# A change to a kernel

A Trainium2 kernel in raw Bass for eight cores. Each change is traced through the code before it is run; then its result is given, and at the end why.

## The inputs

From the reference program:

~~~python
kernel_name = 'mk_macaron_d2_jaxref_r8_b60e42'
~~~

The reference program's inputs, by name, type and shape, before any split over the cores:

~~~text
L0_attn_x: float32 [16, 256, 128]
L0_attn_w_qkv: float32 [6, 128, 384]
L0_attn_w_out: float32 [6, 128, 128]
L0_attn_b_out: float32 [6, 128]
L0_attn_gamma: float32 [6, 128]
L0_attn_beta: float32 [6, 128]
L0_ffn_gate_w: float32 [8, 128]
L0_ffn_w_gate: float32 [8, 64, 128]
L0_ffn_w_up: float32 [8, 64, 128]
L0_ffn_w_down: float32 [8, 128, 64]
L1_attn_W_in: float32 [128, 512]
L1_attn_conv_k: float32 [4, 1, 256]
L1_attn_conv_b: float32 [256]
L1_attn_W_xproj: float32 [256, 48]
L1_attn_W_dt: float32 [16, 256]
L1_attn_b_dt: float32 [256]
L1_attn_A_log: float32 [256, 16]
L1_attn_D: float32 [256]
L1_attn_W_out: float32 [256, 128]
L1_ffn_wqkv: float32 [2, 128, 1536]
L1_ffn_q_scale: float32 [2, 64]
L1_ffn_k_scale: float32 [2, 64]
L1_ffn_wo: float32 [2, 512, 128]
L1_ffn_ln_g: float32 [2, 128]
L1_ffn_ln_b: float32 [2, 128]
L1_ffn_w1: float32 [2, 128, 682]
L1_ffn_b1: float32 [2, 682]
L1_ffn_w2: float32 [2, 341, 128]
L1_ffn_b2: float32 [2, 128]
~~~

## The kernel

This version passes the check below. Parts that the changes do not touch are left out, as marked.

~~~python
from contextlib import ExitStack
import numpy as np
import concourse.bass as bass
from concourse import mybir
FP32 = mybir.dt.float32
BF16 = mybir.dt.bfloat16
ALU = mybir.AluOpType
ACT = mybir.ActivationFunctionType
AX = mybir.AxisListType
P = 128
CORES = 8
BATCH, SEQ_LEN, DIM = 16, 256, 128
SEQS = BATCH // CORES
# ... lines 14 to 32 left out
    def sem(self, name):
        kind = name.split("_")[0]
        if kind not in self.sems:
            self.sems[kind], self.sem_stacks[kind] = {}, self.stack.enter_context(ExitStack())
        if name not in self.sems[kind]:
            self.sems[kind][name] = self.sem_stacks[kind].enter_context(self.nc.semaphore(name))
        return self.sems[kind][name]
# ... lines 40 to 74 left out
def place(k):
    nc = k.nc
    k.psum = k.stack.enter_context(nc.psum_tensor("psum", [P, 8, 512], FP32))
# ... lines 78 to 85 left out
    k.rot_cos = k.sbuf("rot_cos", [P, layers * (SEQ_LEN // P), 2, HEAD_DIM])
    k.rot_sin = k.sbuf("rot_sin", [P, layers * (SEQ_LEN // P), 2, HEAD_DIM])
# ... lines 88 to 90 left out
    k.ident, k.loc_wa, k.loc_wf = k.const["ident"], k.const["loc_wa"], k.const["loc_wf"]
# ... lines 92 to 108 left out
def prepare_tables(k, pool, piece, pieces):
# ... lines 110 to 112 left out
    if piece < layers:
        for tab, const, by in ((k.rot_cos, "loc_cos", "loc_scale"), (k.rot_sin, "loc_sin", "loc_scale_swapped")):
            nc.gpsimd.tensor_tensor(tab[:, T * piece:T * (piece + 1)], k.const[const],
                                    k.const[by][:, piece:piece + 1].broadcast_to([P, T, 2, HEAD_DIM]), ALU.mult)
    if piece == 1:
        nc.gpsimd.tensor_copy(k.loc_mask[:], k.const["loc_mask"])
        nc.gpsimd.tensor_copy(k.loc_ident[:], k.ident)
        pool.wait_ge(k.pack_loaded["ssm"], 16)
    if piece >= layers:
        size = 2 * SSM_STATE // (pieces - layers)
        rows = slice((piece - layers) * size, (piece - layers + 1) * size)
        nc.gpsimd.tensor_copy(k.ssm_pick[:, rows, :], k.const["ssm_pick"][:, rows].unsqueeze(2).broadcast_to([P, size, P]))
def keep_warm(k, pe, out, times):
    for _ in range(times):
        k.nc.tensor.matmul(out[:, 0:P], k.ident[:], k.ident[:], start=True, stop=True)
# ... lines 128 to 143 left out
        last = k.nc.vector.bn_stats(b.stats[:, j, :], tile(j))
# ... lines 145 to 148 left out
        last = k.nc.vector.bn_aggr(b.mv[:, j, :], b.stats[:, j, :])
# ... lines 150 to 155 left out
def norm_apply(k, dve, b, t, out, tile, done):
    dve.wait_ge(b.rstd_ready, t + 1)
    for j in range(b.tiles):
        last = k.nc.vector.tensor_scalar(out(j), tile(j), b.mv[:, j, 0:1], b.rstd[:, j:j + 1],
                                         ALU.subtract, ALU.mult)
    last.then_inc(*done)
def moe_stage(k, name, opening=False, follow=None):
    nc, psum, x = k.nc, k.psum, k.x
# ... lines 164 to 167 left out
    W = GT * P
    C = MOE_CHUNKS
    with ExitStack() as mem:
        def sb(n, shape, dtype=FP32):
            return k.sbuf(f"{name}_{n}", shape, dtype, mem)
# ... lines 173 to 190 left out
        hid = sb("hid", [P, 2, W])
# ... lines 192 to 210 left out
        def bank(u): return psum[:, 3 + u, 0:W]
        def onehot_bank(u): return psum[0:EXPERTS, 3 + u, W:2 * W]
        def gate_ps(s): return psum[:, 5 + s, 0:W]
        def up_ps(s): return psum[:, 5 + s, W:2 * W]
        MASK = psum[:, 7, 0:W]
        def tiles(ap, t):
            return ap[:, bass.ts(t, GT), :]
        def transpose_h(pe, t, u):
            pe.wait_ge(h_ready, t + 1)
            for j in range(GT):
                last = nc.tensor.transpose(bank(u)[:, j * P:(j + 1) * P], h[:, u, j, :], k.ident[:])
# ... lines 222 to 228 left out
        def transpose_scaled(pe, t, u):
            pe.wait_ge(hs_ready, t + 1)
            for j in range(GT):
                nc.tensor.transpose(bank(u)[:, j * P:(j + 1) * P], hs[:, u, j, :], k.ident[:])
            for j in range(GT):
                last = nc.tensor.transpose(onehot_bank(u)[:, j * P:(j + 1) * P],
                                           onehot[:, u, j, :], k.ident[:])
# ... lines 236 to 246 left out
        def down(pe, t, u, c):
            pe.wait_ge(hid_ready, C * t + c + 1)
            for j in range(GT):
                last = nc.tensor.matmul(bank(u)[:, j * P:(j + 1) * P], hid[:, c % 2, j * P:(j + 1) * P],
# ... lines 251 to 264 left out
        def normalize(dve, t, u):
            dve.wait_ge(rstd_ready, t + 1)
            for j in range(GT):
                last = nc.vector.tensor_scalar(h[:, u, j, :], x[:, bass.ts(GT * t + j, 1), :], mv[:, u, j, 0:1],
                                               rstd[:, u, j:j + 1], ALU.subtract, ALU.mult)
            last.then_inc(h_ready, 1)
        def choose(dve, t, u):
# ... lines 272 to 275 left out
            nc.vector.tensor_tensor(is_top[:, u], logits,
                                    top[:, u, :].unsqueeze(2).broadcast_to([P, GT, EXPERTS]),
                                    ALU.is_equal).then_inc(front[u], 1)
            dve.wait_ge(front[u], 3)
            nc.vector.tensor_tensor(ranked[:, u], is_top[:, u], rank[:], ALU.mult).then_inc(front[u], 1)
# ... lines 281 to 283 left out
            nc.vector.tensor_tensor(onehot[:, u], ranked[:, u],
                                    first[:, u, :].unsqueeze(2).broadcast_to([P, GT, EXPERTS]), ALU.is_equal)
            dve.wait_ge(tanh_ready, t + 1)
            nc.vector.tensor_scalar(rw[:, u, :], tanh[:, u, :], 0.5, 0.5, ALU.mult, ALU.add).then_inc(front[u], 1)
            dve.wait_ge(front[u], 6)
            for j in range(GT):
                last = nc.vector.tensor_scalar(hs[:, u, j, :], h[:, u, j, :], rw[:, u, j:j + 1], None, ALU.mult)
            last.then_inc(hs_ready, 1)
        def hidden(dve, t, u, c):
            s = c % 2
            dve.wait_ge(silu_ready, C * t + c + 1)
            nc.vector.tensor_tensor(su[:, s, :], silu[:, s, :], up_ps(s), ALU.mult).then_inc(su_ready, 1)
            dve.wait_ge(su_ready, C * t + c + 1)
            dve.wait_ge(mask_in_psum, C * t + c + 1)
            nc.vector.tensor_tensor(hid[:, s, :], su[:, s, :], MASK, ALU.mult).then_inc(hid_ready, 1)
        def add_result(dve, t, u):
            dve.wait_ge(out_ready, t + 1)
            nc.vector.scalar_tensor_tensor(tiles(x, t), bank(u).rearrange("p (j f) -> p j f", f=DIM), 0.5,
                                           tiles(x, t), ALU.mult, ALU.add).then_inc(x_done, 1)
        def copy_hT(act, t, u):
            act.wait_ge(hT_in_psum, t + 1)
            nc.scalar.activation(hT[:, u, :], bank(u), ACT.Copy).then_inc(hT_ready, 1)
# ... lines 306 to 308 left out
        def copy_hsT(act, t, u):
            act.wait_ge(hsT_in_psum, t + 1)
            nc.scalar.activation(hsT[:, u, :], bank(u), ACT.Copy)
            nc.scalar.activation(maskT[:, u, :], onehot_bank(u), ACT.Copy).then_inc(hsT_ready, 1)
# ... lines 313 to 409 left out
def linear_attention_stage(k, name="lin"):
    nc, psum, x, y = k.nc, k.psum, k.x, k.y
# ... lines 412 to 414 left out
    with ExitStack() as mem:
        def sb(n, shape):
            return k.sbuf(f"{name}_{n}", shape, FP32, mem)
# ... lines 418 to 430 left out
        def sem(n):
            return k.sem(f"{name}_{n}")
# ... lines 433 to 444 left out
        def part(s, bank, at, n): return psum[:, 4 * s + bank, at:at + n]
# ... lines 446 to 452 left out
        def unit(l, s): return SEQS * l + s
# ... lines 454 to 457 left out
        def transpose_h(pe, l, s):
            pe.wait_ge(h_ready, unit(l, s) + 1)
            for j in range(T):
                last = nc.tensor.transpose(hT_ps(s)[:, tile(j)], h[:, s, j, :], k.ident[:])
# ... lines 462 to 501 left out
        def inverse_q(dve, l, s):
            dve.wait_ge(exp_q_ready, unit(l, s) + 1)
            nc.vector.reciprocal(inv_q[:, s, :], sum_q[:, s, :]).then_inc(inv_q_ready, 1)
        def inverse_k(dve, l, s):
            dve.wait_ge(exp_k_ready, unit(l, s) + 1)
            nc.vector.reciprocal(inv_k[:, s, :], sum_k[:, s, :]).then_inc(inv_k_ready, 1)
        def scale_WO(dve, l, s):
            dve.wait_ge(inv_q_ready, unit(l, s) + 1)
            nc.vector.tensor_scalar(WO[:, s, :], W_out(l), inv_q[:, s, :], None, ALU.mult).then_inc(WO_ready, 1)
        def scale_q(dve, l, s):
            dve.wait_ge(qo_in_psum, unit(l, s) + 1)
            dve.wait_ge(inv_k_ready, unit(l, s) + 1)
            for j in range(T):
                last = nc.vector.tensor_scalar(qo[:, s, j, :], qo_ps(s)[:, tile(j)], inv_k[:, s, j:j + 1], None, ALU.mult)
# ... lines 516 to 535 left out
        def copy_vT(act, l, s):
            act.wait_ge(v_in_psum, unit(l, s) + 1)
            nc.scalar.activation(vT[:, s, :], v_ps(s), ACT.Copy).then_inc(vT_ready, 1)
        def copy_G(act, l, s):
            act.wait_ge(G_in_psum, unit(l, s) + 1)
            nc.scalar.activation(G[:, s, :], G_ps(s), ACT.Copy).then_inc(G_ready, 1)
        def add_bias(pool, l, s):
            settle(pool, h_ready, unit(l, s) + 1)
            rows = y[:, rows_of(s), :]
            nc.gpsimd.tensor_tensor(rows, rows, bias[:, l:l + 1, :].broadcast_to([P, T, DIM]), ALU.add).then_inc(bias_added, 1)
# ... lines 546 to 624 left out
def state_space(k, name, mem):
    nc, psum, x = k.nc, k.psum, k.x
    GT = SEQ_LEN // P
    GROUPS = TILES // GT
    W = GT * P
    GS = W // SEQ_LEN
    C = SSM_INNER // P
# ... lines 632 to 639 left out
    def sb(n, shape, dtype=FP32):
        return k.sbuf(f"{name}_{n}", shape, dtype, mem)
# ... lines 642 to 690 left out
    FA, FB = psum[:, 0, 0:W], psum[:, 1, 0:W]
    def b_bank(n): return psum[:, 4 + n % 2, 0:W]
    C_BANK = psum[:, 6, 0:W]
    DRIVE_BANK = psum[:, 2, 0:C * W].rearrange("p (c w) -> p c w", c=C)
    WARM_BANK = psum[:, 3, :]
# ... lines 696 to 698 left out
    def y_bank(c): return psum[:, 7, c * W:(c + 1) * W]
# ... lines 700 to 702 left out
    def pe_front(pe, n, t, u):
        if n == 3:
            pe.wait_ge(h_ready, t + 1)
            for j in range(GT):
                last = nc.tensor.transpose(FB[:, j * P:(j + 1) * P], h[:, j, :], k.ident[:])
# ... lines 708 to 744 left out
    def accumulate(pe, t, n, before):
# ... lines 746 to 748 left out
        for c in range(C):
            last = nc.tensor.matmul(y_bank(c), k.ident[:], read[:, n % DEPTH, c, :],
# ... lines 751 to 781 left out
    def dve_front(dve, n, t, u):
# ... lines 783 to 788 left out
        if 5 <= n < 5 + SSM_TAPS:
# ... lines 790 to 792 left out
            for c in range(C):
                src = padded[:, c, :, tap:tap + SEQ_LEN]
                if tap == 0:
                    nc.vector.tensor_scalar(conv[:, c], src, taps[:, c, 0:1], conv_b[:, c:c + 1],
                                            ALU.mult, ALU.add).then_inc(conv_steps, 1)
                else:
                    dve.wait_ge(conv_steps, C * SSM_TAPS * t + C * (tap - 1) + c + 1)
                    nc.vector.scalar_tensor_tensor(conv[:, c], src, taps[:, c, tap:tap + 1], conv[:, c],
                                                   ALU.mult, ALU.add).then_inc(conv_steps, 1)
# ... lines 802 to 811 left out
        if n == 13:
# ... lines 813 to 815 left out
            nc.vector.tensor_tensor(dtu[:, u], dt[:, u], u_act[:, u], ALU.mult).then_inc(dtu_ready, 1)
    def dve_gate(dve, t, u):
        dve.wait_ge(y_added, DEPTH + N * (t + 1))
        for c in range(C):
            last = nc.vector.scalar_tensor_tensor(gated[:, c, :], u_act[:, u, c, :], skip[:, c:c + 1],
                                                  y_bank(c), ALU.mult, ALU.add)
        last.then_inc(y_left, 1)
    def pool_gate(pool, t, u):
        settle(pool, y_left, t + 1)
        nc.gpsimd.tensor_tensor(gated[:], gated[:], z_act[:, u], ALU.mult).then_inc(gated_ready, 1)
# ... lines 826 to 829 left out
    def dve_drive(dve, t, u, n):
# ... lines 831 to 835 left out
        nc.vector.tensor_tensor(drive_of(t, n), dtu[:, u],
                                psum[:, 4 + n % 2:5 + n % 2, 0:W].broadcast_to([P, C, W]), ALU.mult).then_inc(drive_ready, 1)
    def dve_scan(dve, t, n):
# ... lines 839 to 842 left out
        nc.vector.tensor_tensor_scan(state[:, n % DEPTH].rearrange("p c w -> p (c w)"),
                                     decay[:, n % DEPTH].rearrange("p s l -> p (s l)"),
                                     drive_of(t, n).rearrange("p c w -> p (c w)"), 0.0, ALU.mult, ALU.add)\
# ... lines 846 to 863 left out
    def act_front(act, n, t, u):
        if n == 4:
            act.wait_ge(hT_in_psum, t + 1)
            nc.scalar.activation(hT[:], FB, ACT.Copy).then_inc(hT_ready, 1)
        if n == 5:
            act.wait_ge(padding_zero, 1)
            act.wait_ge(xin_in_psum, t + 1)
            for c, bank in enumerate((FA, FB)):
                last = nc.scalar.activation(padded[:, c, :, PAD:PAD + SEQ_LEN],
                                            bank.rearrange("p (q l) -> p q l", l=SEQ_LEN), ACT.Copy)
# ... lines 874 to 880 left out
        if n == 10:
            act.wait_ge(xdbl_in_psum, t + 1)
            nc.scalar.activation(dt_low[:], FA[0:SSM_RANK, :], ACT.Copy)
            nc.scalar.activation(bc[0:64, u, :], FA[0:64, :], ACT.Copy).then_inc(low_ready, 1)
# ... lines 885 to 903 left out
    def act_work(act, t, u, nxt, prev, follow):
        for n in range(N):
            act.wait_ge(c_in_psum, N * t + n + 1)
            act.wait_ge(read_ready, N * t + n + 1)
            nc.scalar.activation(c_row[:, n % DEPTH, :], C_BANK, ACT.Copy).then_inc(c_ready, 1)
# ... lines 909 to 918 left out
    def pool_work(pool, t, u, nxt, prev, follow):
        for n in range(N):
# ... lines 921 to 924 left out
            nc.gpsimd.tensor_tensor(read[:, s], state[:, s],
                                    c_row[:, s:s + 1, :].broadcast_to([P, C, W]), ALU.mult).then_inc(read_ready, 1)
# ... lines 927 to 934 left out
    def prepare_dve(dve):
        nc.vector.memset(padded[:], 0.0).then_inc(padding_zero, 1)
        dve.wait_ge(A_exp_ready, 1)
        nc.vector.tensor_scalar(A[:], A[:], -1.0, None, ALU.mult).then_inc(A_ready, 1)
# ... lines 939 to 941 left out
    def main(follow):
        nonlocal decay, drive, state, c_row, read, gated
        with ExitStack() as work:
            def sb(n, shape):
                return k.sbuf(f"{name}_{n}", shape, FP32, work)
# ... lines 947 to 999 left out
HEADS, HEAD_DIM, WINDOW = 8, 64, 64
INNER = HEADS * HEAD_DIM
# ... lines 1002 to 1004 left out
def local_attention(k, name, mem):
    nc, psum, x, y = k.nc, k.psum, k.x, k.y
    T = SEQ_LEN // P
    LAYERS = k.shapes["loc_wa"][1]
    HP = HEADS // 2
    HALF = HP // 2
    STEPS = 4
    QK = 2 * INNER
    C = HID_CHUNKS
# ... lines 1014 to 1021 left out
    def sb(n, shape, dtype=FP32):
        return k.sbuf(f"{name}_{n}", shape, dtype, mem)
# ... lines 1024 to 1031 left out
    v = sb("v", [P, SEQS, T, INNER])
    v_mid = sb("v_mid", [P, SEQS, INNER])
    outer = [NormBuffers(k, f"{name}_outer{s}", f"loc_outer{s}", T, mem) for s in range(SEQS)]
    def sem(n):
        return k.sem(f"loc_{n}")
    edge_zero, x_done = sem("edge_zero"), sem("x_done")
    y_for_attn, y_for_ffn = sem("y_for_attn"), sem("y_for_ffn")
    hT_in_psum, hT_ready = sem("hT_in_psum"), sem("hT_ready")
    v_in_psum, v_ready = sem("v_in_psum"), sem("v_ready")
    def q_and_k(what):
        return sem(f"q_{what}"), sem(f"k_{what}")
    qk_in_psum, square_ready, by_sin_ready = q_and_k("in_psum"), q_and_k("square_ready"), q_and_k("by_sin_ready")
    ss_ready, inv_norm_ready = q_and_k("ss_ready"), q_and_k("inv_norm_ready")
    sum_ready, rot_ready = q_and_k("sum_ready"), q_and_k("rot_ready")
# ... lines 1046 to 1052 stand in the diff
    fhT_in_psum, fhT_ready = sem("fhT_in_psum"), sem("fhT_ready")
    up_done, gelu_ready, hid_ready = sem("up_done"), sem("gelu_ready"), sem("hid_ready")
    ffn_in_psum, bias_added = sem("ffn_in_psum"), sem("bias_added")
    HT = psum[:, 3, 0:SEQ_LEN]
    def qk_bank(j, b): return psum[:, 2 * j + b, :]
    def v_bank(j): return psum[:, j, :]
# ... lines 1059 to 1064 stand in the diff
    def a_ps(s, c): return f_half(s, (2, 3, 1)[c], 0)
    def g_ps(s, c): return f_half(s, (2, 3, 1)[c], 1)
    def unit(l, s): return SEQS * l + s
    def rows_of(s): return slice(T * s, T * (s + 1))
    def after(eng, sem, value):
        if value > 0:
            eng.wait_ge(sem, value)
    def transpose_rows(pe, l, s):
        pe.wait_ge(y_for_attn, unit(l, s) + 1)
        for b in range(2):
            after(pe, qkT_ready[b], T * unit(l, s))
        for j in range(T):
            last = nc.tensor.transpose(HT[:, j * P:(j + 1) * P], y[:, T * s + j, :], k.ident[:])
        last.then_inc(hT_in_psum, 1)
# ... lines 1079 to 1086 left out
    def transpose_qk(pe, l, s, j, b):
# ... lines 1088 to 1093 left out
        for c in range(HP):
            last = nc.tensor.transpose(qkT_bank(j, b)[:, c * P:(c + 1) * P],
                                       qk[:, j, b * INNER + c * P:b * INNER + (c + 1) * P], k.ident[:])
        last.then_inc(qkT_in_psum[b], 1)
    def scores(pe, l, s, half):
        n = unit(l, s)
        if half == 0:
# ... lines 1101 to 1104 left out
            after(pe, oT_ready, 2 * n - 1)
            after(pe, y_for_ffn, n)
        else:
            after(pe, oT_ready, 2 * n)
            after(pe, prob_T_ready, STEPS * n)
        for e in range(2):
            nc.tensor.matmul(score_bank(2 * half + e), ident_bf[:], mask[:], start=True, stop=False, skip_group_check=True)
        W = WINDOW
        blocks = ((slice(0, P), slice(0, P), 0, slice(0, P)),
                  (slice(0, P), slice(P, P + W), 1, slice(P, P + W)),
                  (slice(0, W), slice(P + W, 2 * P), 1, slice(W, P)),
                  (slice(W, P), slice(P + W, 2 * P), 1, slice(P + W, 2 * P)))
        for c in range(HALF):
            for rows, cols, j, keys in blocks:
                for e in range(2):
                    d = slice(HEAD_DIM * e, HEAD_DIM * (e + 1))
                    last = nc.tensor.matmul(score_bank(2 * half + e)[rows, 2 * c * P + cols.start:2 * c * P + cols.stop],
                                            qT[d, s, HALF * half + c, j * P + rows.start:j * P + rows.stop],
                                            kT[d, s, HALF * half + c, keys],
# ... lines 1124 to 1130 stand in the diff
    def weighted(pe, l, s, half):
        n = unit(l, s)
        pe.wait_ge(v_ready, T * (n + 1))
        pe.wait_ge(prob_T_ready, STEPS * n + 2 * half + 2)
        for c in range(HALF):
            for cols, values in ((slice(0, P), v[:, s, 0]), (slice(P, P + WINDOW), v_mid[:, s]),
                                 (slice(P + WINDOW, 2 * P), v[:, s, 1])):
                for e in range(2):
                    head = 2 * (HALF * half + c) + e
                    last = nc.tensor.matmul(
                        o_bank(half)[HEAD_DIM * e:HEAD_DIM * (e + 1), c * SEQ_LEN + cols.start:c * SEQ_LEN + cols.stop],
# ... lines 1142 to 1147 stand in the diff
            for c in range(HP):
                last = nc.tensor.matmul(ATTN[:, j * P:(j + 1) * P], oT[:, c, j * P:(j + 1) * P], w_o(l)[:, c, :],
                                        start=(c == 0), stop=(c == HP - 1))
        last.then_inc(attn_in_psum, 1)
    def shift_rows(pe, l, s):
        pe.wait_ge(y_for_ffn, unit(l, s) + 1)
        if s == 0:
            for b in range(2):
                pe.wait_ge(qkT_ready[b], T * (unit(l, 1) + 1))
        nc.tensor.matmul(shifted_ps(s), shift[:], y[:, rows_of(s), DIM // 2:DIM], start=True, stop=False,
                         skip_group_check=True)
        nc.tensor.matmul(shifted_ps(s)[:, 1:T, :], carry[:], y[:, T * s:T * (s + 1) - 1, DIM // 2:DIM],
                         start=False, stop=True, skip_group_check=True).then_inc(shifted_in_psum, 1)
    def transpose_normed(pe, l, s):
        pe.wait_ge(fh_ready, unit(l, s) + 1)
        for j in range(T):
            last = nc.tensor.transpose(f_half(s, 1, 0)[:, j * P:(j + 1) * P], fh[:, s, j, :], k.ident[:])
        last.then_inc(fhT_in_psum, 1)
    def up(pe, l, s, c):
        pe.wait_ge(fhT_ready, unit(l, s) + 1)
        nc.tensor.matmul(g_ps(s, c), w_1(l)[:, C + c, :], fhT[:, s, :], start=True, stop=True)
        nc.tensor.matmul(a_ps(s, c), w_1(l)[:, c, :], fhT[:, s, :], start=True, stop=True).then_inc(up_done, 1)
    def down(pe, l, s, c):
        pe.wait_ge(hid_ready, C * unit(l, s) + c + 1)
        for j in range(T):
            last = nc.tensor.matmul(f_half(s, 0, 1)[:, j * P:(j + 1) * P], hid[:, s, c, j * P:(j + 1) * P],
# ... lines 1174 to 1177 left out
    def by_head(ap):
        return ap.rearrange("p (h d) -> p h d", d=HEAD_DIM)
    def table(tab, l, j, b, cols):
        return tab[:, T * l + j, b:b + 1, cols].broadcast_to([P, HEADS, cols.stop - cols.start])
    def rotate(dve, l, s, j, b):
        i = T * unit(l, s) + j
        H = HEAD_DIM // 2
        lo, hi = slice(0, H), slice(H, HEAD_DIM)
# ... lines 1186 to 1188 left out
        nc.vector.tensor_tensor(by_head(qk[:, j, b * INNER:(b + 1) * INNER]), raw,
                                table(rot_cos, l, j, b, slice(0, HEAD_DIM)), ALU.mult)
        nc.vector.tensor_tensor(out[:, :, lo], raw[:, :, hi], table(rot_sin, l, j, b, lo), ALU.mult)
        nc.vector.tensor_tensor(out[:, :, hi], raw[:, :, lo], table(rot_sin, l, j, b, hi), ALU.mult)\
# ... lines 1193 to 1197 left out
        dve.wait_ge(square_ready[b], i + 1)
        nc.vector.tensor_reduce(ss[:, s, j, of(b)], by_head(square[:, j, b * INNER:(b + 1) * INNER]), AX.X, ALU.add)\
          .then_inc(ss_ready[b], 1)
    def unit_norm(dve, l, s, j, b):
        i = T * unit(l, s) + j
        dve.wait_ge(sum_ready[b], i + 1)
        dve.wait_ge(inv_norm_ready[b], i + 1)
        half = by_head(qk[:, j])[:, of(b)]
        nc.vector.scalar_tensor_tensor(half, inv_norm[:, s, j, of(b)].unsqueeze(2).broadcast_to([P, HEADS, HEAD_DIM]),
                                       INV_NORM_MAX, half, ALU.min, ALU.mult).then_inc(rot_ready[b], 1)
    def by_row(ap):
        return ap.rearrange("p (g c) -> p g c", c=P)
    def row_tops(dve, l, s, a):
# ... lines 1211 to 1224 stand in the diff
        nc.vector.tensor_tensor(rows, ATTN.rearrange("p (j f) -> p j f", f=DIM), rows, ALU.add).then_inc(y_for_ffn, 1)
    def ffn_statistics(dve, l, s):
        n = unit(l, s)
        dve.wait_ge(shifted_in_psum, n + 1)
        for j in range(T):
            nc.vector.bn_stats(f_stats[:, s, j, 0:6], y[:, T * s + j, 0:DIM // 2])
            last = nc.vector.bn_stats(f_stats[:, s, j, 6:12], shifted_ps(s)[:, j, :])
        last.then_inc(f_stats_done, 1)
        settle(dve, f_stats_done, n + 1)
        for j in range(T):
            last = nc.vector.bn_aggr(f_mv[:, s, j, :], f_stats[:, s, j, :])
        last.then_inc(f_mean_done, 1)
        dve.wait_ge(f_mean_done, n + 1)
        nc.vector.tensor_scalar(f_var[:, s, :], f_mv[:, s, :, 1], EPS, None, ALU.add).then_inc(f_var_ready, 1)
    def ffn_normalize(dve, l, s):
        dve.wait_ge(f_rstd_ready, unit(l, s) + 1)
        for j in range(T):
            for h, src in ((0, y[:, T * s + j, 0:DIM // 2]), (1, shifted_ps(s)[:, j, :])):
                last = nc.vector.tensor_scalar(fh[:, s, j, h * DIM // 2:(h + 1) * DIM // 2], src, f_mv[:, s, j, 0:1],
                                               f_rstd[:, s, j:j + 1], ALU.subtract, ALU.mult)
        last.then_inc(fh_ready, 1)
    def ffn_affine(dve, l, s):
        dve.wait_ge(fhT_in_psum, unit(l, s) + 1)
        nc.vector.tensor_scalar(fhT[:, s, :], f_half(s, 1, 0), ln_g[:, l:l + 1], ln_b[:, l:l + 1],
                                ALU.mult, ALU.add).then_inc(fhT_ready, 1)
    def hidden(dve, l, s, c):
        dve.wait_ge(gelu_ready, C * unit(l, s) + c + 1)
        nc.vector.scalar_tensor_tensor(hid[:, s, c, :], a_ps(s, c), b1[:, 2 * C * l + c:2 * C * l + c + 1],
                                       gelu[:, s, c, :], ALU.add, ALU.mult).then_inc(hid_ready, 1)
# ... lines 1254 to 1259 left out
    def shifted_copy(dst, src, done):
        H = DIM // 2
        nc.scalar.activation(dst[0:H, :], src[0:H, :], ACT.Copy).then_inc(done, 1)
        nc.scalar.activation(dst[H:DIM, 1:SEQ_LEN], src[H:DIM, 0:SEQ_LEN - 1], ACT.Copy).then_inc(done, 1)
# ... lines 1264 to 1270 left out
    def copy_v(act, l, s, j):
        act.wait_ge(v_in_psum, T * unit(l, s) + j + 1)
        half = slice(WINDOW, P) if j == 0 else slice(0, WINDOW)
        nc.scalar.activation(v_mid[half, s, :], v_bank(j)[half, :], ACT.Copy)
        nc.scalar.activation(v[:, s, j, :], v_bank(j), ACT.Copy).then_inc(v_ready, 1)
    def copy_qkT(act, l, s, j, b):
        act.wait_ge(qkT_in_psum[b], T * unit(l, s) + j + 1)
        nc.scalar.activation((qT, kT)[b][:, s, :, j * P:(j + 1) * P],
                             qkT_bank(j, b).rearrange("p (c n) -> p c n", n=P), ACT.Copy).then_inc(qkT_ready[b], 1)
    def exponential(act, l, s, a):
        act.wait_ge(top_ready, STEPS * unit(l, s) + a + 1)
        for g in range(STEPS):
            cols = slice(g * P, (g + 1) * P)
            last = nc.scalar.activation(prob[:, a, cols], score_bank(a)[:, cols], ACT.Exp,
                                        bias=neg_top[:, a, g:g + 1], accum_out=total[:, a, g:g + 1])
        last.then_inc(exp_ready, 1)
# ... lines 1287 to 1297 stand in the diff
        nc.scalar.activation(gelu[:, s, c, :], g_ps(s, c), ACT.Gelu, bias=b1[:, i:i + 1]).then_inc(gelu_ready, 1)
    def add_sin(pool, l, s, j, b):
        i = T * unit(l, s) + j
        settle(pool, by_sin_ready[b], i + 1)
        half = slice(b * INNER, (b + 1) * INNER)
        nc.gpsimd.tensor_tensor(qk[:, j, half], qk[:, j, half], by_sin[:, j, half], ALU.add)\
          .then_inc(sum_ready[b], 1)
    def inverse_norms(pool, l, s, j, b):
        pool.wait_ge(ss_ready[b], T * unit(l, s) + j + 1)
        nc.gpsimd.tensor_tensor(inv_norm[:, s, j, of(b)], ss[:, s, j, of(b)], k.neg_half[:, 0:HEADS], ALU.pow)\
          .then_inc(inv_norm_ready[b], 1)
    def ffn_rstd(pool, l, s):
        pool.wait_ge(f_var_ready, unit(l, s) + 1)
        nc.gpsimd.tensor_tensor(f_rstd[:, s, :], f_var[:, s, :], k.neg_half[:, 0:T], ALU.pow).then_inc(f_rstd_ready, 1)
    def add_bias(pool, l, s):
        settle(pool, fh_ready, unit(l, s) + 1)
        rows = y[:, rows_of(s), :]
        nc.gpsimd.tensor_tensor(rows, rows, b2[:, l:l + 1, :].broadcast_to([P, T, DIM]), ALU.add).then_inc(bias_added, 1)
# ... lines 1316 to 1321 left out
    def finish(dve, s):
        dve.wait_ge(y_for_attn, SEQS * LAYERS + s + 1)
        nc.vector.scalar_tensor_tensor(x[:, rows_of(s), :], y[:, rows_of(s), :], 0.5, x[:, rows_of(s), :],
                                       ALU.mult, ALU.add).then_inc(x_done, 1)
# ... lines 1326 to 1367 left out
            copy_v(act, 0, 0, n - 14)
        if n in (16, 17):
            for j in range(T):
                copy_qkT(act, 0, 0, j, (QUERIES, KEYS)[n - 16])
    def begin_pool(pool, n):
        if n == 6:
            norm_rstd(k, pool, outer[0], 0)
        if n in (11, 12):
            add_sin(pool, 0, 0, n - 11, KEYS)
            inverse_norms(pool, 0, 0, n - 11, QUERIES)
        if n in (13, 14):
            add_sin(pool, 0, 0, n - 13, QUERIES)
        if n == 15:
# ... lines 1381 to 1396 stand in the diff
            f_rstd = sb("f_rstd", [P, SEQS, T])
            fh = sb("fh", [P, SEQS, T, DIM])
            fhT = sb("fhT", [P, SEQS, SEQ_LEN])
            gelu = sb("gelu", [P, SEQS, C, SEQ_LEN])
            hid = sb("hid", [P, SEQS, C, SEQ_LEN])
            with nc.Block() as block:
                @block.tensor
                def _(pe):
                    for l in range(LAYERS):
                        more = l + 1 < LAYERS
                        scores(pe, l, 0, 0)
                        transpose_rows(pe, l, 1)
                        project(pe, l, 1, 0, KEYS)
                        scores(pe, l, 0, 1)
                        project(pe, l, 1, 0, QUERIES)
                        project(pe, l, 1, 1, QUERIES)
                        transpose_prob(pe, l, 0, 0)
                        transpose_prob(pe, l, 0, 1)
# ... lines 1415 to 1424 stand in the diff
                        attention_out(pe, l, 0)
                        transpose_qk(pe, l, 1, 1, QUERIES)
                        shift_rows(pe, l, 0)
                        scores(pe, l, 1, 0)
                        scores(pe, l, 1, 1)
                        transpose_normed(pe, l, 0)
                        transpose_prob(pe, l, 1, 0)
                        up(pe, l, 0, 0)
                        up(pe, l, 0, 1)
                        up(pe, l, 0, 2)
                        transpose_prob(pe, l, 1, 1)
                        transpose_prob(pe, l, 1, 2)
                        transpose_prob(pe, l, 1, 3)
# ... lines 1438 to 1449 stand in the diff
                            follow.pe(pe, 4)
                        attention_out(pe, l, 1)
                        if more:
                            project(pe, l + 1, 0, 0, QUERIES)
                        if not more:
                            keep_warm(k, pe, psum[:, 3, :], WARM["tail_out"])
                        shift_rows(pe, l, 1)
                        if not more and follow:
                            follow.pe(pe, 6)
                        if more:
                            project(pe, l + 1, 0, 1, QUERIES)
                            project(pe, l + 1, 0, 1, KEYS)
                        if not more:
                            keep_warm(k, pe, psum[:, 3, :], WARM["tail_normed"])
                        transpose_normed(pe, l, 1)
                        if more:
                            project_v(pe, l + 1, 0, 1)
                            keep_warm(k, pe, psum[:, 7, :], WARM["loc_normed1"])
# ... lines 1468 to 1471 left out
                        if not more:
                            keep_warm(k, pe, psum[:, 3, :], WARM["tail_up"])
# ... lines 1474 to 1482 left out
                        down(pe, l, 1, 1)
                        if more:
                            transpose_qk(pe, l + 1, 0, 0, QUERIES)
                            transpose_qk(pe, l + 1, 0, 1, QUERIES)
                        down(pe, l, 1, 2)
                @block.vector
                def _(dve):
                    outer_statistics(dve, 1)
                    outer_apply(dve, 1)
                    if follow:
                        follow.prepare_dve(dve)
                    for l in range(LAYERS):
                        more = l + 1 < LAYERS
# ... lines 1496 to 1534 stand in the diff
                            finish(dve, 0)
                        if not more and follow:
                            follow.dve(dve, 2)
                            follow.dve(dve, 3)
                            follow.dve(dve, 5)
                            follow.dve(dve, 6)
                            follow.dve(dve, 7)
                            follow.dve(dve, 8)
                        add_attention(dve, l, 1)
                        if more:
                            head_squares(dve, l + 1, 0, 0, KEYS)
                        ffn_statistics(dve, l, 1)
                        if more:
# ... lines 1548 to 1574 left out
                def _(act):
                    if follow:
                        follow.prepare_act(act)
                    for l in range(LAYERS):
                        more = l + 1 < LAYERS
                        copy_hT(act, l, 1)
                        exponential(act, l, 0, 0)
                        exponential(act, l, 0, 1)
                        square_qk(act, l, 1, 0, KEYS)
                        exponential(act, l, 0, 2)
                        square_qk(act, l, 1, 0, QUERIES)
                        copy_prob_T(act, l, 0, 0)
                        exponential(act, l, 0, 3)
                        copy_prob_T(act, l, 0, 1)
                        copy_prob_T(act, l, 0, 2)
# ... lines 1590 to 1600 stand in the diff
                        exponential(act, l, 1, 0)
                        exponential(act, l, 1, 1)
                        exponential(act, l, 1, 2)
                        exponential(act, l, 1, 3)
                        copy_prob_T(act, l, 1, 0)
                        gate(act, l, 0, 0)
                        gate(act, l, 0, 1)
                        gate(act, l, 0, 2)
# ... lines 1609 to 1620 stand in the diff
                            square_qk(act, l + 1, 0, 1, QUERIES)
                        if not more and follow:
                            follow.act(act, 5)
                        if more:
                            square_qk(act, l + 1, 0, 1, KEYS)
                            copy_v(act, l + 1, 0, 1)
                        if not more and follow:
                            follow.act(act, 9)
                        gate(act, l, 1, 0)
                        if more:
                            copy_v(act, l + 1, 0, 0)
                            copy_qkT(act, l + 1, 0, 0, KEYS)
                        gate(act, l, 1, 1)
# ... lines 1634 to 1644 left out
                def _(pool):
                    norm_rstd(k, pool, outer[1], 0)
                    for l in range(LAYERS):
# ... lines 1648 to 1657 left out
                        add_bias(pool, l, 0)
                        if more:
                            add_sin(pool, l + 1, 0, 0, KEYS)
                            inverse_norms(pool, l + 1, 0, 0, KEYS)
                        if not more and follow:
                            follow.pool(pool, 2)
                        ffn_rstd(pool, l, 1)
                        if more:
                            inverse_norms(pool, l + 1, 0, 0, QUERIES)
                            inverse_norms(pool, l + 1, 0, 1, QUERIES)
                            add_sin(pool, l + 1, 0, 1, KEYS)
                        add_bias(pool, l, 1)
                        if more:
# ... lines 1671 to 1677 stand in the diff
    with nc.Block() as block:
        @block.sync
        def _(sp):
            sp.dma_start(k.dram["out"], k.x[:]).then_inc(k.stored, 16)
            sp.wait_ge(k.stored, 16)
def build(nc, dram, shapes):
    with ExitStack() as stack:
        k = Core(nc, dram, shapes, stack)
        place(k)
        local = local_attention(k, "loc", stack)
        with ExitStack() as opening:
            load_stage(k, opening)
            moe_stage(k, "moe1", opening=True)
# ... lines 1691 to 1700 left out
def shape_constants():
    c = {"ident": np.eye(P, dtype=np.float32)}
    expert_of = 2 * np.arange(MOE_CHUNKS)[:, None] + np.arange(P)[None, :] // EXPERT_HID
    c["moe_sel"] = (np.arange(EXPERTS)[:, None, None] == expert_of[None]).astype(np.float32)
    c["moe_rank"] = np.broadcast_to(EXPERTS - np.arange(EXPERTS, dtype=np.float32), (P, 2, EXPERTS))
# ... lines 1706 to 1709 left out
    half = np.arange(0, HEAD_DIM, 2, dtype=f)
    inv_freq = f(1.0) / f(10000.0) ** (half / f(HEAD_DIM))
    pos = np.arange(SEQ_LEN, dtype=f)
    angle = pos[:, None] * inv_freq[None, :]
    base = (half + f(0.4 * HEAD_DIM)) / f(1.4 * HEAD_DIM)
# ... lines 1715 to 1717 left out
    def by_tile(v):
        return v.reshape(SEQ_LEN // P, P, 2, HEAD_DIM).swapaxes(0, 1).astype(f)
# ... lines 1720 to 1722 left out
    own, before, never = j <= i, j >= i, np.zeros((WINDOW, WINDOW), bool)
# ... lines 1724 to 1730 left out
def layouts(i):
# ... lines 1732 to 1740 left out
    a["lin_bias"] = np.broadcast_to(i["L0_attn_b_out"], (P,) + i["L0_attn_b_out"].shape)
# ... lines 1742 to 1758 left out
    hid = i["L1_ffn_w2"].shape[1]
    def pad(v, axis):
        width = [(0, 0)] * v.ndim
        width[axis] = (0, HID_CHUNKS * P - hid)
# ... lines 1763 to 1765 left out
    a["loc_wf"] = np.concatenate([pad(w1[..., :hid], 2), pad(w1[..., hid:], 2), w2], axis=2).swapaxes(0, 1)
    b1 = np.stack([pad(b1[:, :hid], 1), pad(b1[:, hid:], 1)], axis=1)
    a["loc_b1"] = b1.reshape(layers * 2 * HID_CHUNKS, P).T
    a["loc_b2"] = np.broadcast_to(i["L1_ffn_b2"], (P,) + i["L1_ffn_b2"].shape)
# ... lines 1770 to 1772 left out
    a["loc_scale"] = np.broadcast_to(scale, (P,) + scale.shape)
    a["loc_scale_swapped"] = np.broadcast_to(np.roll(scale, HEAD_DIM // 2, axis=-1), (P,) + scale.shape)
    return a
PACKS = {
    "first": ("ident", "moe_gate", "moe_rank", "moe_sel"),
# ... lines 1778 to 1808 left out
~~~

## The check

Each version is built for the chip and then run in the instruction-level simulator with its race detector on. The run must end, and the outputs must be finite and agree with the reference within bounds. A version can fail by a data race, a semaphore race, a deadlock, NaN or inf, wrong values, a read of memory that it has not written, or a refusal by the build. The simulator fills memory that was never written with NaN and refuses most reads of bytes that still belong to an earlier tile. The race detector takes semaphore waits and drains, with what follows from them, as order. Queue order serves between TensorE's matmuls and transposes, except in the row-tile case below; on another engine it does not order a compute instruction's write after an earlier compute instruction's read, whatever the distance. It also counts as data races, when nothing orders them, two engines on one PSUM bank and 32-partition quadrant, reads included; two matmuls from different row tiles of one tiling mode into one bank and quadrant; and two Pool instructions in which different Q7 cores both read or both write the same 16 partitions, the cores being counted from each operand's start partition. A wait on an engine's compute instruction covers its earlier compute instructions. Most reads of SBUF or PSUM bytes last written under another tensor's name are refused, padding included.

## Change 1, to the kernel above

~~~diff
--- before.py
+++ after.py
@@ -1046,7 +1046,8 @@
     qkT_in_psum, qkT_ready = q_and_k("T_in_psum"), q_and_k("T_ready")
     scores_in_psum, top_ready = sem("scores_in_psum"), sem("top_ready")
     exp_ready, inv_total_ready = sem("exp_ready"), sem("inv_total_ready")
-    prob_ready, prob_T_in_psum, prob_T_ready = sem("prob_ready"), sem("prob_T_in_psum"), sem("prob_T_ready")
+    prob_T_in_psum, prob_T_ready = sem("prob_T_in_psum"), sem("prob_T_ready")
+    totals_in_psum, totals_ready = sem("totals_in_psum"), sem("totals_ready")
     oT_in_psum, oT_ready, attn_in_psum = sem("oT_in_psum"), sem("oT_ready"), sem("attn_in_psum")
     shifted_in_psum, f_stats_done, f_mean_done = sem("shifted_in_psum"), sem("f_stats_done"), sem("f_mean_done")
     f_var_ready, f_rstd_ready, fh_ready = sem("f_var_ready"), sem("f_rstd_ready"), sem("fh_ready")
@@ -1059,6 +1060,7 @@
     def qkT_bank(j, b): return psum[:, (2 + b, b)[j], :]
     def score_bank(a): return psum[:, 4 + a, :]
     def o_bank(half): return psum[:, 4 + 2 * half, :]
+    def total_bank(half): return psum[:, 5 + 2 * half, :]
     ATTN = psum[:, 5, 0:SEQ_LEN]
     def f_half(s, bank, half): return psum[:, 4 * s + bank, half * SEQ_LEN:(half + 1) * SEQ_LEN]
     def shifted_ps(s): return f_half(s, 0, 0)[:, 0:T * DIM // 2].rearrange("p (j f) -> p j f", j=T)
@@ -1124,7 +1126,7 @@
                                             start=False, stop=True, skip_group_check=True)
         last.then_inc(scores_in_psum, 1)
     def transpose_prob(pe, l, s, a):
-        pe.wait_ge(prob_ready, STEPS * unit(l, s) + a + 1)
+        pe.wait_ge(exp_ready, STEPS * unit(l, s) + a + 1)
         for g in range(4):
             last = nc.tensor.transpose(score_bank(a)[:, g * P:(g + 1) * P], prob[:, a, g * P:(g + 1) * P], k.ident[:])
         last.then_inc(prob_T_in_psum, 1)
@@ -1142,6 +1144,13 @@
                         values[:, HEAD_DIM * head:HEAD_DIM * (head + 1)],
                         prob_T[:, 2 * half + e, 2 * c * P + cols.start:2 * c * P + cols.stop], start=True, stop=True)
         last.then_inc(oT_in_psum, 1)
+    def spread_totals(pe, l, s, half):
+        n = unit(l, s)
+        pe.wait_ge(inv_total_ready, 2 * n + half + 1)
+        pe.wait_ge(prob_T_ready, STEPS * n + 2 * half + 2)
+        for g in range(STEPS):
+            last = nc.tensor.transpose(total_bank(half)[:, g * P:(g + 1) * P], inv_total[:, half, g * P:(g + 1) * P], k.ident[:])
+        last.then_inc(totals_in_psum, 1)
     def attention_out(pe, l, s):
         pe.wait_ge(oT_ready, 2 * unit(l, s) + 2)
         for j in range(T):
@@ -1211,14 +1220,18 @@
         dve.wait_ge(scores_in_psum, 2 * unit(l, s) + a // 2 + 1)
         nc.vector.tensor_reduce(neg_top[:, a, :], by_row(score_bank(a)), AX.X, ALU.max, negate=True)\
           .then_inc(top_ready, 1)
-    def divide(dve, l, s, a):
-        i = STEPS * unit(l, s) + a
-        dve.wait_ge(exp_ready, i + 1)
-        nc.vector.reciprocal(inv_total[:, a, :], total[:, a, :]).then_inc(inv_total_ready, 1)
-        dve.wait_ge(inv_total_ready, i + 1)
-        nc.vector.tensor_tensor(by_row(prob[:, a]), by_row(prob[:, a]),
-                                inv_total[:, a, :].unsqueeze(2).broadcast_to([P, STEPS, P]),
-                                ALU.mult).then_inc(prob_ready, 1)
+    def invert_totals(dve, l, s, half):
+        dve.wait_ge(exp_ready, STEPS * unit(l, s) + 2 * half + 2)
+        nc.vector.reciprocal(inv_total[:, half].rearrange("p (g e d) -> p e g d", e=2, d=HEAD_DIM),
+                             total[:, 2 * half:2 * half + 2, :].unsqueeze(3).broadcast_to([P, 2, STEPS, HEAD_DIM]))\
+          .then_inc(inv_total_ready, 1)
+    def divide(dve, l, s, half):
+        dve.wait_ge(oT_in_psum, 2 * unit(l, s) + half + 1)
+        dve.wait_ge(totals_ready, 2 * unit(l, s) + half + 1)
+        after(dve, attn_in_psum, unit(l, s))
+        nc.vector.tensor_tensor(oT[:, HALF * half:HALF * (half + 1), :],
+                                o_bank(half).rearrange("p (c n) -> p c n", n=SEQ_LEN),
+                                inv_T[:, half].rearrange("p (c n) -> p c n", n=SEQ_LEN), ALU.mult).then_inc(oT_ready, 1)
     def add_attention(dve, l, s):
         dve.wait_ge(attn_in_psum, unit(l, s) + 1)
         rows = y[:, rows_of(s), :]
@@ -1287,11 +1300,9 @@
     def copy_prob_T(act, l, s, a):
         act.wait_ge(prob_T_in_psum, STEPS * unit(l, s) + a + 1)
         nc.scalar.activation(prob_T[:, a, :], score_bank(a), ACT.Copy).then_inc(prob_T_ready, 1)
-    def copy_oT(act, l, s, half):
-        act.wait_ge(oT_in_psum, 2 * unit(l, s) + half + 1)
-        after(act, attn_in_psum, unit(l, s))
-        nc.scalar.activation(oT[:, HALF * half:HALF * (half + 1), :],
-                             o_bank(half).rearrange("p (c n) -> p c n", n=SEQ_LEN), ACT.Copy).then_inc(oT_ready, 1)
+    def copy_totals(act, l, s, half):
+        act.wait_ge(totals_in_psum, 2 * unit(l, s) + half + 1)
+        nc.scalar.activation(inv_T[:, half], total_bank(half), ACT.Copy).then_inc(totals_ready, 1)
     def gate(act, l, s, c):
         act.wait_ge(up_done, C * unit(l, s) + c + 1)
         i = 2 * C * l + C + c
@@ -1381,16 +1392,17 @@
             for j in range(T):
                 inverse_norms(pool, 0, 0, j, KEYS)
     def run(follow):
-        nonlocal neg_top, total, inv_total, prob, prob_T, oT, f_stats, f_mv, f_var, f_rstd, fh, fhT, gelu, hid
+        nonlocal neg_top, total, inv_total, prob, prob_T, oT, inv_T, f_stats, f_mv, f_var, f_rstd, fh, fhT, gelu, hid
         with ExitStack() as work:
             def sb(n, shape):
                 return k.sbuf(f"{name}{1 if follow else 2}_{n}", shape, FP32, work)
             neg_top = sb("neg_top", [P, STEPS, STEPS])
             total = sb("total", [P, STEPS, STEPS])
-            inv_total = sb("inv_total", [P, STEPS, STEPS])
+            inv_total = sb("inv_total", [P, 2, 512])
             prob = sb("prob", [P, STEPS, 512])
             prob_T = sb("prob_T", [P, STEPS, 512])
             oT = sb("oT", [P, HP, SEQ_LEN])
+            inv_T = sb("inv_T", [P, 2, 512])
             f_stats = sb("f_stats", [P, SEQS, T, 2 * 6])
             f_mv = sb("f_mv", [P, SEQS, T, 2])
             f_var = sb("f_var", [P, SEQS, T])
@@ -1415,10 +1427,12 @@
                         project(pe, l, 1, 1, KEYS)
                         transpose_prob(pe, l, 0, 2)
                         project_v(pe, l, 1, 0)
+                        transpose_prob(pe, l, 0, 3)
+                        spread_totals(pe, l, 0, 0)
                         weighted(pe, l, 0, 0)
                         project_v(pe, l, 1, 1)
-                        transpose_prob(pe, l, 0, 3)
                         transpose_qk(pe, l, 1, 0, KEYS)
+                        spread_totals(pe, l, 0, 1)
                         weighted(pe, l, 0, 1)
                         transpose_qk(pe, l, 1, 1, KEYS)
                         transpose_qk(pe, l, 1, 0, QUERIES)
@@ -1438,12 +1452,14 @@
                         down(pe, l, 0, 0)
                         down(pe, l, 0, 1)
                         down(pe, l, 0, 2)
+                        spread_totals(pe, l, 1, 0)
                         weighted(pe, l, 1, 0)
+                        spread_totals(pe, l, 1, 1)
+                        if more:
+                            transpose_rows(pe, l + 1, 0)
+                        weighted(pe, l, 1, 1)
                         if not more and follow:
                             follow.pe(pe, 3)
-                        if more:
-                            transpose_rows(pe, l + 1, 0)
-                        weighted(pe, l, 1, 1)
                         if more:
                             project(pe, l + 1, 0, 0, KEYS)
                         if not more and follow:
@@ -1496,39 +1512,39 @@
                         row_tops(dve, l, 0, 0)
                         row_tops(dve, l, 0, 1)
                         rotate(dve, l, 1, 0, KEYS)
-                        divide(dve, l, 0, 0)
                         row_tops(dve, l, 0, 2)
-                        divide(dve, l, 0, 1)
                         row_tops(dve, l, 0, 3)
                         head_squares(dve, l, 1, 0, KEYS)
-                        divide(dve, l, 0, 2)
                         rotate(dve, l, 1, 0, QUERIES)
+                        invert_totals(dve, l, 0, 0)
                         unit_norm(dve, l, 1, 0, KEYS)
                         rotate(dve, l, 1, 1, KEYS)
+                        invert_totals(dve, l, 0, 1)
                         head_squares(dve, l, 1, 0, QUERIES)
                         head_squares(dve, l, 1, 1, QUERIES)
+                        divide(dve, l, 0, 0)
                         head_squares(dve, l, 1, 1, KEYS)
-                        divide(dve, l, 0, 3)
                         rotate(dve, l, 1, 1, QUERIES)
+                        divide(dve, l, 0, 1)
                         unit_norm(dve, l, 1, 0, QUERIES)
                         unit_norm(dve, l, 1, 1, KEYS)
+                        add_attention(dve, l, 0)
                         unit_norm(dve, l, 1, 1, QUERIES)
-                        add_attention(dve, l, 0)
                         ffn_statistics(dve, l, 0)
                         row_tops(dve, l, 1, 0)
                         ffn_normalize(dve, l, 0)
                         row_tops(dve, l, 1, 1)
                         row_tops(dve, l, 1, 2)
-                        divide(dve, l, 1, 0)
                         row_tops(dve, l, 1, 3)
                         ffn_affine(dve, l, 0)
-                        divide(dve, l, 1, 1)
-                        divide(dve, l, 1, 2)
-                        divide(dve, l, 1, 3)
+                        invert_totals(dve, l, 1, 0)
                         hidden(dve, l, 0, 0)
                         hidden(dve, l, 0, 1)
                         hidden(dve, l, 0, 2)
+                        invert_totals(dve, l, 1, 1)
+                        divide(dve, l, 1, 0)
                         add_ffn(dve, l, 0)
+                        divide(dve, l, 1, 1)
                         if more:
                             rotate(dve, l + 1, 0, 0, KEYS)
                         if not more:
@@ -1590,11 +1606,11 @@
                         square_qk(act, l, 1, 1, QUERIES)
                         copy_v(act, l, 1, 0)
                         square_qk(act, l, 1, 1, KEYS)
-                        copy_oT(act, l, 0, 0)
+                        copy_prob_T(act, l, 0, 3)
+                        copy_totals(act, l, 0, 0)
                         copy_v(act, l, 1, 1)
-                        copy_prob_T(act, l, 0, 3)
+                        copy_totals(act, l, 0, 1)
                         copy_qkT(act, l, 1, 0, KEYS)
-                        copy_oT(act, l, 0, 1)
                         copy_qkT(act, l, 1, 0, QUERIES)
                         copy_qkT(act, l, 1, 1, KEYS)
                         copy_qkT(act, l, 1, 1, QUERIES)
@@ -1609,12 +1625,12 @@
                         copy_prob_T(act, l, 1, 1)
                         copy_prob_T(act, l, 1, 3)
                         copy_prob_T(act, l, 1, 2)
-                        copy_oT(act, l, 1, 0)
+                        copy_totals(act, l, 1, 0)
+                        copy_totals(act, l, 1, 1)
                         if more:
                             copy_hT(act, l + 1, 0)
                         if not more and follow:
                             follow.act(act, 4)
-                        copy_oT(act, l, 1, 1)
                         if more:
                             square_qk(act, l + 1, 0, 0, KEYS)
                             square_qk(act, l + 1, 0, 0, QUERIES)
@@ -1671,7 +1687,7 @@
                             add_sin(pool, l + 1, 0, 0, QUERIES)
                             inverse_norms(pool, l + 1, 0, 1, KEYS)
                             add_sin(pool, l + 1, 0, 1, QUERIES)
-    neg_top = total = inv_total = prob = prob_T = oT = f_stats = f_mv = f_var = f_rstd = fh = fhT = gelu = hid = None
+    neg_top = total = inv_total = prob = prob_T = oT = inv_T = f_stats = f_mv = f_var = f_rstd = fh = fhT = gelu = hid = None
     return Steps(run, begin_pe, begin_dve, begin_act, begin_pool)
 def store_stage(k):
     nc = k.nc
~~~

### Trace

1. The diff in order.
 - Semaphores: `prob_ready` goes; `totals_in_psum` and `totals_ready` come.
 - `total_bank(half)` names PSUM bank 5 or 7.
 - `transpose_prob` now waits on `exp_ready`.
 - `spread_totals` is new on PE: it reads `inv_total` and writes banks 5 and 7.
 - `divide` splits into `invert_totals` (SBUF to SBUF) and a new `divide` (`o_bank` times `inv_T` into `oT`).
 - `copy_oT` becomes `copy_totals` on ACT, writing `inv_T`.
 - `inv_total` grows to [P, 2, 512], and `inv_T` is new at the same size.
 - The PE, DVE and ACT sequences are reordered. `add_attention(l, 0)` moves before one `unit_norm`, and `follow.pe(3)` moves after `weighted(l, 1, 1)`.

2. Arithmetic and layout. Scores for a = 2*half+e sit at column `2*c*P + ...`, so group g = 2c+j holds query tile j of chunk c, and `total[:, a, g]` is its row sum. `invert_totals` writes `inv_total[p, half, 128g + 64e + d] = 1/total[p, 2*half+e, g]`. Transposing group g gives row 64e+d, column 128g+query. For g=3 that is columns 384:512, which is c=1, j=1. `weighted` writes `o_bank(half)[64e:64e+64, c*256 + cols]`, and c=1, queries 128:256 is also 384:512. The factor lines up for every head. Deferring the division past a linear product keeps the value in fp32.

3. Operand legality. The reciprocal has output free dims 2, 4, 64 with steps 64, 128, 1, and an input of 2, 4, 64 with a zero last step; three free dims fit. The new `divide` takes one PSUM input, one SBUF input and an SBUF output, all [P, 2, 256]. The Trainium skill's PSUM page allows VectorE one tensor input from PSUM. The transposes are fp32 and [128, 128], and four fill one bank exactly.

4. Does every new buffer have a writer before its first read? The four exponentials write all of `total`. `invert_totals` waits for `exp_ready` 2 (half 0) and 4 (half 1) in unit 0, and the ACT order is a = 0, 1, 2, 3. It fills all 512 columns of its half. `spread_totals` waits for `inv_total_ready` 1, then 2. `copy_totals` writes 512 columns of `inv_T`, and `divide` waits for `totals_ready` 1, then 2. The masked `prob` is fully written by exponentials over g = 0..3.

5. Can `spread_totals` write bank 5 or 7 while another engine uses it? Bank 5 last held the transpose for a=1. The wait `prob_T_ready >= 4n+2` covers ACT copies 0 and 1. For s=1 the ACT order is 0, 1, 3, 2, so half 1 matters: its wait is 4n+4, all four copies. Bank 7 is free. `weighted` half 0 writes bank 4 after copy 0, and half 1 writes bank 6 after value 4n+4.

6. When are these banks rewritten? `scores(n, half 0)` waits for `oT_ready` 2n-1 and `y_for_ffn` n. Value 2n-1 means `divide(n-1, 0)` finished, which waited on `totals_ready` for bank 5 and read bank 4. Half 1 waits for 2n, covering banks 6 and 7. `attention_out` writes ATTN in bank 5 after `oT_ready` 2n+2. The s=1 FFN banks 4 to 7 follow `attention_out` in PE order. No second engine meets PE there.

7. Does `transpose_prob` still have its order without the DVE multiply? It writes `score_bank(a)`, read by `row_tops` and by the exponential. `exp_ready` 4n+a+1 covers the exponential, which itself waited on `top_ready`. The only writer of `prob` is now ACT.

8. Overwrites in the next unit.
 - `inv_T`: `copy_totals(n)` waits on PE's `spread_totals(n)`, issued after both `scores(n)` waits on `oT_ready`, so `divide(n-1)` is done.
 - `inv_total`: `invert_totals(n)` follows `divide(n-1)` on DVE, which waited on `totals_ready` from ACT after PE's read.
 - `total`: `exponential(n)` waits on `top_ready` from `row_tops(n)`, issued after both `invert_totals(n-1)`.
 - `neg_top`: the removed divides carried `exp_ready`; `invert_totals(n-1, half 1)` waits for 4n before `row_tops(n, 0)`, so the order survives.
 - `prob`: ACT waited for `prob_T_in_psum` in all four copies before the next exponentials.
 - `oT`: `after(dve, attn_in_psum, unit)` holds the write until PE's earlier reads end.

9. Deadlock in s=0? DVE reaches `divide(0,0)` after `head_squares(l,1,1,QUERIES)`. It needs PE through `transpose_prob 3`, `spread_totals 0` and `weighted 0`, and ACT through `square_qk(1,1,KEYS)`, copy 3 and `copy_totals 0`. PE needs `invert_totals 0`, already issued on DVE. `divide(0,1)` needs `transpose_qk(1,0,KEYS)` on PE. That depends on `unit_norm(1,0,KEYS)` and, for its bank 3, on `rotate(1,1,KEYS)` and ACT's `square_qk(1,1,KEYS)`; the first two are earlier on DVE, and the last is ahead of copy 3 on ACT. The exact waits in its body are left out. ACT's `copy_totals 1` precedes `copy_qkT`, while PE's transpose precedes `spread_totals 1`, and neither needs the copy first.

10. `add_attention(l,0)` needs `attention_out`, behind `transpose_qk(1,1,KEYS)` and `transpose_qk(1,0,QUERIES)`. Their unit norms are both ahead of it on DVE. The `unit_norm(1,1,QUERIES)` now behind it feeds only the PE transpose after `attention_out`. No cycle forms.

11. Deadlock in s=1? `invert_totals(1,1)` waits on ACT exponentials, which precede the gates. PE's `transpose_rows(l+1,0)` needs `add_ffn(l,0)`, behind `divide(1,0)`. That needs `spread_totals(1,0)`, `weighted(1,0)` and `copy_totals(1,0)`, all ahead of the transpose. `divide(1,1)` comes after `add_ffn`, and `weighted(1,1)` after the transpose. In the last layer `follow.pe(3)` waits for `h_ready` with nothing of this stage behind an unissued `divide`.

12. Resources. One semaphore more is net; SBUF grows 4032 + 4096 = 8128 bytes per partition. The total cannot be formed because many allocations are left out, so this remains a small open risk.

13. Weighing. The riskiest new access is the transpose of reciprocals into banks 5 and 7 among the probability copies; `pe.wait_ge(prob_T_ready, STEPS * n + 2 * half + 2)` closes it, and `oT_ready` guards reuse. Values, order and progress all hold on the printed lines, so the forecast is a pass, with space the chief doubt.

Verdict before the run: it passes the check (chance of passing: 85 in 100).

### Result

The version passed the check. It also gave the right result on a Trainium2 chip.

## Why change 1 passed

A near version deadlocked:

~~~text
DeadlockException: Deadlock detected!
simulate(): machine quiescent with 13 timeline(s) still parked — deadlock:
  Core 0: PE waits for DVE, DVE waits for PE.
  Core 0: PE is stuck at I-2331 (Matmult, kernel.py:707): ssm_h_ready (Sem231) is 0 and must be >= 1. DVE I-2714 (TensorScalarPtr, kernel.py:159) would add 1, but comes 11 instructions after I-2698, where DVE is stuck; 1 more instruction would add to it.
  Core 0: DVE is stuck at I-2698 (EventSemaphore, just before kernel.py:1232): loc_oT_in_psum (Sem150) is 7 and must be >= 8. PE I-2352 (Matmult, kernel.py:1142) would add 1, but comes 19 instructions after I-2331, where PE is stuck; 8 more instructions would add to it.
[cut]
~~~

From that version to this one:

~~~diff
--- before.py
+++ after.py
@@ -1455,10 +1455,10 @@
                         spread_totals(pe, l, 1, 0)
                         weighted(pe, l, 1, 0)
+                        spread_totals(pe, l, 1, 1)
+                        if more:
+                            transpose_rows(pe, l + 1, 0)
+                        weighted(pe, l, 1, 1)
                         if not more and follow:
                             follow.pe(pe, 3)
-                        if more:
-                            transpose_rows(pe, l + 1, 0)
-                        spread_totals(pe, l, 1, 1)
-                        weighted(pe, l, 1, 1)
                         if more:
                             project(pe, l + 1, 0, 0, KEYS)
@@ -1627,9 +1627,9 @@
                         copy_prob_T(act, l, 1, 2)
                         copy_totals(act, l, 1, 0)
+                        copy_totals(act, l, 1, 1)
                         if more:
                             copy_hT(act, l + 1, 0)
                         if not more and follow:
                             follow.act(act, 4)
-                        copy_totals(act, l, 1, 1)
                         if more:
                             square_qk(act, l + 1, 0, 0, KEYS)
~~~

The easiest place to break is the last layer's handover to `follow`. On DVE, `divide(dve, l, 1, 1)` stands ahead of the follow stage's `norm_apply`, which supplies `ssm_h_ready`. On PE, `follow.pe(pe, 3)` waits for that semaphore with `pe.wait_ge(h_ready, t + 1)`. `divide` at unit 3, half 1 waits for `oT_in_psum` 2*3+1+1 = 8, so `weighted(pe, l, 1, 1)` must come before `follow.pe(pe, 3)`; here it does.

The near version had them the other way round. PE stuck at I-2331 wanting `ssm_h_ready` 1, and DVE stuck at I-2698 with `loc_oT_in_psum` 7 of 8. Each missing increment, I-2714 on DVE and I-2352 on PE, stood behind its own engine's stuck instruction, so neither could be reached.

The ACT hunk matters too. `divide` also waits for `totals_ready` 8, and `follow.act(act, 4)` waits for the transpose of `follow.pe(pe, 3)`. With `copy_totals(act, l, 1, 1)` behind it, the cycle would likely close through ACT (not run alone).

`transpose_rows(pe, l + 1, 0)` may stay ahead of `weighted`: it needs `add_ffn(dve, l, 0)`, which precedes `divide(dve, l, 1, 1)`. The deciding rule, that each engine's queue stops at an unmet wait, shows in the code and the message.

The trace in hindsight. The forecast was right. Step 11 was the deciding place and handled the `transpose_rows` case soundly, but it passed over the tightest one. False in step 11: "nothing of this stage behind an unissued divide". The producer of `h_ready` is itself behind `divide(dve, l, 1, 1)`, and on PE `attention_out(pe, l, 1)` follows `follow.pe(pe, 3)` and waits for that divide. Safety comes from `weighted(pe, l, 1, 1)` and `copy_totals(act, l, 1, 1)` standing before the follow steps. Step 13 therefore named the writes into banks 5 and 7 as the riskiest access and space as the chief doubt, not this order. Steps 9 and 10 rested partly on left-out waits, and step 12 left the space total open; the result settles that the version builds and runs without a cycle.

To carry over. When a change makes an in-order engine wait for another engine's result, list for each call into the following stage which semaphore it waits for, and check that its producer is not queued behind a wait whose own producers on PE or ACT come after that call.
